# A change to a kernel

A Trainium2 kernel in raw Bass. Each change is traced through the code before it is run; then its result is given, and at the end why.

## The inputs

From the reference program:

~~~python
kernel_name = 'mk_sandwich_d1_jaxref_r8_afa092'
_drawn_inputs = setup_inputs
def setup_inputs(seed: int=0):
    np.random.seed(seed)
    _w = jnp.asarray
    def _L0_attn_setup():
        import jax, jax.numpy as jnp
        import numpy as np
        B, S, E, H = (4, 512, 128, 16)
        D = E // H
        def _phi(x):
            return jax.nn.elu(x) + 1.0
        key = jax.random.key(seed)
        k1, k2, k3 = jax.random.split(key, 3)
        x = jax.random.normal(k1, (B, S, E), dtype=jnp.float32)
        W_qkv = jax.random.normal(k2, (E, 3 * E), dtype=jnp.float32) * E ** (-0.5)
        b_qkv = jnp.zeros((3 * E,), dtype=jnp.float32)
        W_proj = jax.random.normal(k3, (E, E), dtype=jnp.float32) * E ** (-0.5)
        b_proj = jnp.zeros((E,), dtype=jnp.float32)
        return {'x': x, 'W_qkv': W_qkv, 'b_qkv': b_qkv, 'W_proj': W_proj, 'b_proj': b_proj}
    _L0_attn_in = _L0_attn_setup()
    def _L0_ffn_setup():
        import jax, jax.numpy as jnp
        import numpy as np
        EPS = 1e-05
        LN_EPS = 1e-05
        NUM_EXPERTS = 8
        TOP_K = 2
        HIDDEN = 128
        INTER = 256
        def _swiglu(x, wg, wu, wd):
            return jax.nn.silu(x @ wg) * (x @ wu) @ wd
        key = jax.random.key(seed)
        ks = jax.random.split(key, 10)
        B, S, H, I, E = (8, 512, HIDDEN, INTER, NUM_EXPERTS)
        std_h = 1.0 / np.sqrt(H)
        std_i = 1.0 / np.sqrt(I)
        return {'x': jax.random.normal(ks[0], (B, S, H), dtype=jnp.float32), 'ln_scale': jnp.ones((H,), dtype=jnp.float32), 'ln_bias': jnp.zeros((H,), dtype=jnp.float32), 'gate_w': jax.random.normal(ks[1], (E, H), dtype=jnp.float32) * 0.01, 'Wg': jax.random.normal(ks[2], (E, H, I), dtype=jnp.float32) * std_h, 'Wu': jax.random.normal(ks[3], (E, H, I), dtype=jnp.float32) * std_h, 'Wd': jax.random.normal(ks[4], (E, I, H), dtype=jnp.float32) * std_i, 'sWg': jax.random.normal(ks[5], (H, I), dtype=jnp.float32) * std_h, 'sWu': jax.random.normal(ks[6], (H, I), dtype=jnp.float32) * std_h, 'sWd': jax.random.normal(ks[7], (I, H), dtype=jnp.float32) * std_i}
    _L0_ffn_in = _L0_ffn_setup()
    _d = {'L0_attn_x': _L0_attn_in['x'], 'L0_attn_W_qkv': _L0_attn_in['W_qkv'], 'L0_attn_b_qkv': _L0_attn_in['b_qkv'], 'L0_attn_W_proj': _L0_attn_in['W_proj'], 'L0_attn_b_proj': _L0_attn_in['b_proj'], 'L0_ffn_ln_scale': _L0_ffn_in['ln_scale'], 'L0_ffn_ln_bias': _L0_ffn_in['ln_bias'], 'L0_ffn_gate_w': _L0_ffn_in['gate_w'], 'L0_ffn_Wg': _L0_ffn_in['Wg'], 'L0_ffn_Wu': _L0_ffn_in['Wu'], 'L0_ffn_Wd': _L0_ffn_in['Wd'], 'L0_ffn_sWg': _L0_ffn_in['sWg'], 'L0_ffn_sWu': _L0_ffn_in['sWu'], 'L0_ffn_sWd': _L0_ffn_in['sWd']}
    _x0 = _d['L0_attn_x']
    _d['L0_attn_x'] = jax.random.normal(jax.random.fold_in(jax.random.key(seed), 1), (8, 1024, 128), dtype=_x0.dtype)
    del _x0
    return _d
def setup_inputs(seed=0):
    import zlib
    import numpy as np
    out = dict(_drawn_inputs(seed))
    spreads = {'L0_attn_b_qkv': (0.0, 0.1),
     'L0_attn_b_proj': (0.0, 0.1),
     'L0_ffn_ln_scale': (1.0, 0.2),
     'L0_ffn_ln_bias': (0.0, 0.1)}
    factors = {}
    for name, (base, spread) in spreads.items():
        noise = np.random.default_rng([zlib.crc32(name.encode()), seed]).standard_normal(out[name].shape)
        drawn = base * np.exp(spread * noise) if base else spread * noise
        out[name] = jnp.asarray(drawn.astype(out[name].dtype))
    for name, factor in factors.items():
        out[name] = (out[name] * factor).astype(out[name].dtype)
    return out
~~~

## The kernel

This version passes the check below. Parts that the changes do not touch are left out, as marked.

~~~python
import concourse.bass as bass
from concourse import mybir
from contextlib import ExitStack
P = 128
E = 128
B, S = 8, 1024
NT = S // P
HEADS, D = 16, 8
INTER = 256
IC = INTER // P
NE = 8
TOK = B * S
CAP = TOK + P
ROW = E + 16
UNITS = 2 * TOK // P + NE
SLOTS = NE * CAP + NE * P
PADS = 2 * (NE * P + NE * P)
SLOTS_C = 4
LANES = 4
PAIRS_FIRST = 4
C_ADD_AT = (11, 12)
POOL_ADDS = 6
C_GROUPS = ((0, 2, 8), (2, 2, 8), (4, 2, 8), (6, 1, 5), (7, 1, 5))
QU = 8
GROUPS = UNITS // QU
HALF = QU // 2
LN_EPS = 1e-5
EPS = 1e-5
SHIFT = 17
X_STATS_AT = (16, 18, 19, 21, 22, 24, 25, 27)
PHI_AT = (15, 17, 20, 23, 26, 28, 31)
WEIGHTS_AT = (17, 19, 22, 23, 26, 27, 29)
ROUTER_AT = (50, 51, 52, 53, 54, 55, 56, 57, 58, 59, 60, 61, 62, 63, 64, 65, 66)
PRODUCTS_AT = (46, 53, 64, 72)
SLOTS_AT = (67, 68, 69, 70)
RANK_AT = 4
SETUP_AT = (12, 13, 14, 15, 16, 17, 18, 19, 20, 21, 22, 23)
FIRST_XNORM = 4
STAGES = 7
LATE = 2
LATE_EARLY = 3
LATE_EARLY_AT = (17, 27)
COUNT_AT = 5
TABLE_AT = 4
PACK_AT = 5
XNT_AT = 6
Q_AT = 6
XN_AT = 5
KEEP = 2 * NT * E + NT
def program(nc, x, w_qkv, b_qkv, w_proj, b_proj, ln_scale, ln_bias, gate_w, wg, wu, wd, swg, swu, swd, out):
    f32, f32r, bf16, i32 = mybir.dt.float32, mybir.dt.float32r, mybir.dt.bfloat16, mybir.dt.int32
    ALU, ACT, AX = mybir.AluOpType, mybir.ActivationFunctionType, mybir.AxisListType
    ds = bass.ds
    x_v = x.rearrange("b (p t) f -> b p (t f)", t=NT)
    out_v = out.rearrange("b (p t) f -> b p (t f)", t=NT)
    slots_dram = nc.dram_tensor("slots_dram", (SLOTS, ROW), f32, kind="Internal").ap()
    routed_dram = nc.dram_tensor("routed_dram", (2 * TOK + PADS, E), f32, kind="Internal").ap()
    routed_v = routed_dram[0:2 * TOK, :].rearrange("(b p t) f -> b p (t f)", b=B, p=P)
    ctx = ExitStack()
    with ctx:
        def sb(name, shape, dt=f32):
            return ctx.enter_context(nc.sbuf_tensor(name, shape, dt))
        def pb(name):
            return ctx.enter_context(nc.psum_tensor(name, [P, 512], f32))
        def sem(name):
            return ctx.enter_context(nc.semaphore(name))
# ... lines 67 to 87 left out
        minus1 = sb("minus1", [P, 1])
        rank_of = sb("rank_of", [P, NE])
        region = sb("region", [P, NE])
        tok2 = sb("tok2", [P, B * NT])
# ... lines 92 to 96 left out
        gu_stage = keep[:, B - 2:B, 0:NE // 2 * 2 * INTER]
        u_row = [sb(f"u_row{i}", [P, NT, ROW]) for i in range(2)]
        slot_i = [sb(f"slot_i{i}", [P, 2 * NT], i32) for i in range(2)]
        spare_rows = u_row[1]
        xn = sb("xn", [P, NT, E])
        xnT = sb("xnT", [P, S])
# ... lines 103 to 110 left out
        zr = sb("zr", [P, 2, 2, HEADS])
        nb_r = [sb(f"nb_r{i}", [P, 2 * NT]) for i in range(2)]
        uT = sb("uT", [P, S])
        st_a = sb("st_a", [P, NT, 6])
        st_r = [sb(f"st_r{i}", [P, 2 * NT, 6]) for i in range(2)]
        sum_a, gap_a, mean_a = (sb(f"{i}_a", [P, NT]) for i in ("sum", "gap", "mean"))
        sum_r, gap_r, mean_r, var_r = (sb(f"{i}_r", [P, 2 * NT]) for i in ("sum", "gap", "mean", "var"))
        ve_a, nt_a, r_a = (sb(f"{i}_a", [P, NT]) for i in ("ve", "nt", "r"))
        ve_r, nt_r = sb("ve_r", [P, 3 * NT]), sb("nt_r", [P, 3 * NT])
        r_r = [sb(f"r_r{i}", [P, 3 * NT]) for i in range(2)]
        r_4 = sb("r_4", [P, NT])
        ve = sb("ve", [P, 2 * NT])
        nt_ = sb("nt_", [P, 2 * NT])
        lg = sb("lg", [P, NT, NE])
        lg2 = sb("lg2", [P, NT, NE])
        cand = sb("cand", [P, NT, NE])
        oh1 = sb("oh1", [P, NT, NE])
        oh2 = sb("oh2", [P, NT, NE])
        oh_bf = sb("oh_bf", [P, NT, NE], bf16)
        total = sb("total", [P, NE])
        total_new = sb("total_new", [P, NE])
        total_bf = sb("total_bf", [P, NE], bf16)
        m1 = sb("m1", [P, NT])
        m2 = sb("m2", [P, NT])
        i1 = sb("i1", [P, NT])
        i2 = sb("i2", [P, NT])
        r_in = sb("r_in", [P, NT, NE + 1])
        r_exp = sb("r_exp", [P, NT, NE + 1])
        esum = sb("esum", [P, NT])
        den = sb("den", [P, NT])
        wden = sb("wden", [P, NT])
        pos = sb("pos", [P, NT, NE])
        slot_f = sb("slot_f", [P, 2 * NT])
        act_s = sb("act_s", [P, 2, 512])
        hid_s = sb("hid_s", [P, 2, 2, 512])
        act_g = sb("act_g", [P, 2, INTER])
        hid = sb("hid", [P, 2, INTER])
        hidT = sb("hidT", [P, 2, INTER])
        xb = u_row[0]
        yb = att
        xbT = [sb("xbT_hi", [P, 2, P], f32r), sb("xbT_lo", [P, 2, P], f32r)]
        yi = sb("yi", [P, QU], i32)
        other = sb("other", [P, QU])
        yw = sb("yw", [P, QU])
        cnt = sb("cnt", [P, NE])
# ... lines 156 to 181 left out
        bank_g = [pb("bank_g0"), pb("bank_g1")]
        bank_h = [pb("bank_h0"), pb("bank_h1")]
        ring = [bank_g[0], bank_h[0], bank_g[1], bank_h[1]]
        w_loaded, sw_loaded, ew_loaded = sem("w_loaded"), sem("sw_loaded"), sem("ew_loaded")
        x_loaded = [sem("x_loaded0"), sem("x_loaded1")]
        consts = sem("consts")
        spare_in = sem("spare_in")
        setup = sem("setup")
        setup_ps = sem("setup_ps")
        attn_ps, xnT_ps, q_ps, kv_ps, sum_ps = sem("attn_ps"), sem("xnT_ps"), sem("q_ps"), sem("kv_ps"), sem("sum_ps")
        uT_ps, logit_ps, rank_ps = sem("uT_ps"), sem("logit_ps"), sem("rank_ps")
        gu_ps, ht_ps, y_ps, xbT_ps = sem("gu_ps"), sem("ht_ps"), sem("y_ps"), sem("xbT_ps")
        cnt_ps = sem("cnt_ps")
        sgate_ps, sup_ps, sy_ps = sem("sgate_ps"), sem("sup_ps"), sem("sy_ps")
        xnT_sb, q_exp, kv_exp, uT_sb, r_done = sem("xnT_sb"), sem("q_exp"), sem("kv_exp"), sem("uT_sb"), sem("r_done")
        xbT_hi = sem("xbT_hi")
        ssilu, sy_sb = sem("ssilu"), sem("sy_sb")
        silu, ht_sb, y_sb = sem("silu"), sem("ht_sb"), sem("y_sb")
        y_normed = sem("y_normed")
        pool_added = sem("pool_added")
        norm_done = sem("norm_done")
        u_dve, u_act, xn_act = sem("u_dve"), sem("u_act"), sem("xn_act")
        logit_read, rank_read = sem("logit_read"), sem("rank_read")
        dve = sem("dve")
        sp_passed = sem("sp_passed")
        dve_passed, pool_passed = sem("dve_passed"), sem("pool_passed")
        att_sb, pq_sb, pk_sb, kvm_sb = sem("att_sb"), sem("pq_sb"), sem("pk_sb"), sem("kvm_sb")
        x1_done = sem("x1_done")
        r_ready, oh_ready, slots_ready, rc_ready = sem("r_ready"), sem("oh_ready"), sem("slots_ready"), sem("rc_ready")
        hid_sb, xbT_lo, yi_sb = sem("hid_sb"), sem("xbT_lo"), sem("yi_sb")
        w_split = sem("w_split")
        shid_sb = sem("shid_sb")
        pads_ready, table_ready = sem("pads_ready"), sem("table_ready")
        res_ready = sem("res_ready")
        lane_out = [sem("lane_out0"), sem("lane_out1"), sem("lane_out2"), sem("lane_out3")]
        pads_in = sem("pads_in")
        xb_in = [sem("xb_in0"), sem("xb_in1")]
        y_out = [sem("y_out0"), sem("y_out1")]
        stored = sem("stored")
        pair_in = [sem(f"pair_in{i}") for i in range(SLOTS_C)]
        pair_sum, pair_read = sem("pair_sum"), sem("pair_read")
        def of(b, n, k=0):
            return b * n + k
        def is_int(b):
            return isinstance(b, int)
        def pair(b):
            e = b % 2 * (NE // 2)
            return wgu[b % SLOTS_C // 2][:, e:e + NE // 2, :].bitcast(f32).rearrange("p e n -> p (e n)").rearrange("p (t c n) -> p t c n", c=2, n=E)
        def late(b):
            return is_int(b) and b >= B - LATE
        def uT_at(b):
            return xnT if is_int(b) and b == B - 1 else uT
        def kept(b, a, z):
            return keep[:, ds(b, 1), a:z].rearrange("p b n -> p (b n)")
        def schedule(step):
            for s in range(B + 2):
                step(s, s % 2)
        def has(b):
            return not is_int(b) or 0 <= b < B
        block = ctx.enter_context(nc.Block())
        @block.sync
        def _(sp):
            def load_x(b):
                if b >= 2:
                    sp.wait_ge(x_loaded[b % 2], 16 * (b // 2))
                sp.dma_start(kept(b, 0, NT * E), x_v[b, :, :]).then_inc(x_loaded[b % 2], 16)
            load_x(0)
            sp.dma_start(wqkv[:, :], w_qkv).then_inc(w_loaded, 16)
# ... lines 250 to 282 left out
            def load_unit(n, i):
                row = sp.value_load(unit_row[0:1, ds(n, 1)], min_val=0, max_val=SLOTS - P)
                sp.dma_start(xb[:, i, :], slots_dram[ds(row, P), :]).then_inc(xb_in[i // HALF], 16)
            for i in range(QU):
                load_unit(i, i)
            with sp.Fori(1, GROUPS) as j:
                for i in range(QU):
                    if i % HALF == 0:
                        sp.wait_ge(yi_sb, of(j, 2, i // HALF - 1))
                        sp.sem_inc(sp_passed, 1)
                    sp.wait_ge(xbT_ps, of(j, QU, i - QU + 1))
                    load_unit(j * QU + i, i)
            def load_pair(b):
                if b >= SLOTS_C:
                    sp.wait_ge(pair_read, b - SLOTS_C + 1)
                sp.dma_start(pair(b).rearrange("p t c n -> p (t c n)"), routed_v[b, :, :]).then_inc(pair_in[b % SLOTS_C], 16)
            def store(b):
                if b < POOL_ADDS:
                    sp.wait_ge(pool_added, b + 1)
                else:
                    sp.wait_ge(res_ready, b - POOL_ADDS + 1)
                sp.dma_start(out_v[b, :, :], kept(b, 0, NT * E)).then_inc(stored, 16)
            for i in range(2):
                sp.wait_ge(y_out[i], 16 * HALF * GROUPS)
# ... lines 307 to 314 left out
        def _(pool):
            g = nc.gpsimd
            n = [0]
            def link(ins):
                n[0] += 1
                ins.then_inc(setup, 1)
            link(g.memset(ident[:, :], 0.0))
            link(g.memset(ones[:, :], 1.0))
# ... lines 323 to 354 left out
            for stage, (hi, lo) in halves:
                g.tensor_tensor(lo, stage, hi.bitcast(f32), ALU.subtract).then_inc(w_split, 1)
            def scatter(k, par):
                pool.wait_ge(slots_ready, k + 1)
                for i in range(2 * NT):
                    t, c = divmod(i, 2)
                    if i % LANES == 0:
                        if k < B - 1 and (k or i):
                            for lane in lane_out:
                                pool.wait_ge(lane, 16 * (k * (2 * NT // LANES) + i // LANES))
                        pool.sem_inc(pool_passed, 1)
                    g.indirect_dma_start(slots_dram, bass.IndirectOffsetOnAxis(ap=slot_i[par][:, c * NT + t:c * NT + t + 1], axis=0),
                                         u_row[par][:, t, :], None).then_inc(lane_out[i % LANES], 16)
            for k in range(B):
                scatter(k, k % 2)
            def scatter_y(n_, i, half):
                pool.wait_ge(y_sb, n_ + 1)
                pool.wait_ge(yi_sb, half)
                pool.sem_inc(pool_passed, 1)
                g.indirect_dma_start(routed_dram, bass.IndirectOffsetOnAxis(ap=yi[:, i:i + 1], axis=0), yb[:, i, :], None).then_inc(y_out[i // HALF], 16)
# ... lines 375 to 377 left out
            def add_pair(b):
                pool.wait_ge(pair_in[b % SLOTS_C], 16 * (b // SLOTS_C + 1))
                pool.sem_inc(pool_passed, 1)
                g.tensor_tensor(pair(b)[:, :, 0, :], pair(b)[:, :, 0, :], pair(b)[:, :, 1, :], ALU.add).then_inc(pair_sum, 1)
            def add_x1(b):
                pool.wait_ge(y_normed, b + 1)
                g.tensor_tensor(kept(b, 0, NT * E), kept(b, 0, NT * E), kept(b, NT * E, 2 * NT * E), ALU.add).then_inc(pool_added, 1)
            for b in range(PAIRS_FIRST):
                add_pair(b)
# ... lines 387 to 391 left out
        def _(pe):
# ... lines 393 to 397 left out
            def attn(k, uses):
                pe.wait_ge(kvm_sb, of(k, 1, 1))
                pe.wait_ge(pq_sb, of(k, 2, 2))
                for i in uses:
                    if i < 2:
                        pe.wait_ge(pk_sb, of(k, 4, 4))
                    else:
                        pe.wait_ge(att_sb, of(k, 4, i - 1))
                    for h in range(2):
                        t = 2 * i + h
                        last = mm(bank_p[i % 2][:, 256 * h:256 * h + E + HEADS], pqT[:, t * P:(t + 1) * P], kvm[:, :], start=True, stop=True)
                    last.then_inc(attn_ps, 1)
            def transpose_xn(f):
                pe.wait_ge(xn_act, of(f, 1, 1))
                for i in range(2):
                    if has(f - 2):
                        if i == 0:
                            pe.wait_ge(uT_sb, of(f, 2, -2))
                        else:
                            pe.wait_ge(rank_read, f - 1)
                    elif has(f - 1):
                        if i == 0:
                            pe.wait_ge(kvm_sb, f)
                        else:
                            pe.wait_ge(xnT_sb, 2 * f)
                    for t in range(4 * i, 4 * i + 4):
                        last = nc.tensor.transpose(bank_t[i][:, (t % 4) * P:(t % 4 + 1) * P], xn[:, t, :], ident[:, :])
                    last.then_inc(xnT_ps, 1)
            def queries(f):
                for i in range(2):
                    pe.wait_ge(xnT_sb, of(f, 2, i + 1))
                    if not is_int(f) or f > 0:
                        pe.wait_ge(att_sb, of(f, 4, i - 1))
                    mm(bank_p[i][:, :], bias_bf[:, 0:E], ones_bf[:, :], start=True, stop=False)
                    mm(bank_p[i][:, :], wqkv[:, 0:E], xnT[:, i * 512:(i + 1) * 512], start=False, stop=True).then_inc(q_ps, 1)
            def keys_values(f):
                for i in range(4):
                    if i < 2:
                        pe.wait_ge(pq_sb, of(f, 2, i + 1))
                    else:
                        pe.wait_ge(pk_sb, of(f, 4, i - 1))
                    for h in range(2):
                        t = 2 * i + h
                        o = bank_p[i % 2][:, 256 * h:256 * h + 256]
                        mm(o, ones_bf[:, 0:P], bias_bf[:, E:3 * E], start=True, stop=False)
                        last = mm(o, xnT[:, t * P:(t + 1) * P], wqkv[:, E:3 * E], start=False, stop=True)
                    last.then_inc(kv_ps, 1)
                for t in range(NT):
                    if t % 2 == 0:
                        pe.wait_ge(pk_sb, of(f, 4, t // 2 + 1))
                    last = mm(bank_t[0][:, 0:E + 1], pk[:, t, :], v1[:, t, :], start=t == 0, stop=t == NT - 1)
                last.then_inc(sum_ps, 1)
            def shared(m, par, stage):
                half = 1 if stage in (3, 5, 6) else 0
                H = m * 2 + half
                k = par * 2 + half
                first = is_int(m) and m == 0 and half == 0
                def gate_up(c, which):
                    bank = ring[(k + 2 * c + which) % 4]
                    last = mm(bank[:, :], swgu[:, which * INTER + c * P:which * INTER + (c + 1) * P], uT_at(m)[:, half * 512:(half + 1) * 512], start=True, stop=True)
                    last.then_inc(sup_ps if which else sgate_ps, 1)
                if stage in (0, 3):
                    pe.wait_ge(uT_sb, of(m, 2, half + 1))
                    if half:
                        pe.wait_ge(shid_sb, of(m, 4, 1))
                    gate_up(0, 0)
                if stage in (1, 3):
                    if half:
                        pe.wait_ge(ssilu, of(m, 4, 2))
                    gate_up(0, 1)
                if stage in (2, 5):
                    gate_up(1, 0)
                    if not first:
                        pe.wait_ge(sy_sb, of(m, 2, half))
                    gate_up(1, 1)
                if stage in (4, 6):
                    pe.wait_ge(shid_sb, of(m, 4, 2 * half + 2))
                    for t in range(4):
                        for c in range(IC):
                            last = mm(ring[k % 4][:, t * P:(t + 1) * P], hid_s[:, half, c, t * P:(t + 1) * P], swdn[:, c * E:(c + 1) * E], start=c == 0, stop=c == IC - 1)
                    last.then_inc(sy_ps, 1)
            def transpose_u(k, par, uses):
                for i in uses:
                    pe.wait_ge(u_act if i else u_dve, of(k, 1, 1))
                    if i == 1 and has(k + 1):
                        pe.wait_ge(kvm_sb, of(k, 1, 2))
                    for t in range(4 * i, 4 * i + 4):
                        last = nc.tensor.transpose(bank_t[1 - i][:, (t % 4) * P:(t % 4 + 1) * P], u_row[par][:, t, 0:E], ident[:, :])
                    last.then_inc(uT_ps, 1)
            def logits(k):
                for t in range(NT):
                    if t % 4 == 0:
                        pe.wait_ge(uT_sb, of(k, 2, t // 4 + 1))
                    last = mm(bank_t[1][:, t * NE:(t + 1) * NE], uT_at(k)[:, t * P:(t + 1) * P], gate_c[:, :], start=True, stop=True)
                last.then_inc(logit_ps, 1)
            def ranks(m):
                pe.wait_ge(oh_ready, of(m, 1, 1))
                o = bank_t[1]
                oh = oh_bf[:, :, :].rearrange("p t e -> p (t e)")
                mm(o[:, 64:128], tri[:, :], oh, start=True, stop=False)
                for s in range(1, NT):
                    mm(o[:, 64 + s * NE:128], ones_bf[:, 0:P], oh[:, 0:(NT - s) * NE], start=False, stop=False)
                mm(o[:, 64:128], ones_bf[:, 0:P], total_bf[:, :].unsqueeze(1).to_broadcast([P, NT, NE]), start=False, stop=True).then_inc(rank_ps, 1)
            def step(s, par):
                m = s - 1
# ... lines 503 to 525 left out
            def late_stages(a, z):
                for i in range(a, z):
                    shared(B - LATE + i // STAGES, (B - LATE + i // STAGES) % 2, i % STAGES)
                    if i == COUNT_AT:
                        pe.wait_ge(oh_ready, B + 1)
                        mm(bank_t[0][:, 0:NE], ones_bf[:, 0:P], total_bf[:, :], start=True, stop=True).then_inc(cnt_ps, 1)
# ... lines 532 to 542 left out
            def load_pack(j):
                pe.reg_load(pack_reg, unit_pack[0:1, ds(j, 1)])
            def group_experts():
                at = {i: 3 * (i if i >= 0 else QU + 2 + i) for i in range(-2, QU)}
                number = pe.snap(pack_reg, min_val=0, max_val=(1 << 3 * (QU + 2)) - 1)
                return {i: ((number >> at[i]) & (NE - 1)).with_bounds(min_val=0, max_val=NE - 1) for i in at}
            def transpose_x(j, i):
                if i % HALF == 0:
                    pe.wait_ge(xb_in[i % QU // HALF], (j + i // QU) * 16 * HALF + 16 * HALF)
                nc.tensor.transpose(bank_t[i % 2][:, 0:E], xb[:, i % QU, 0:E], ident[:, :]).then_inc(xbT_ps, 1)
            def hid_t(n_, i):
                pe.wait_ge(hid_sb, n_ + 1)
                for c in range(IC):
                    last = nc.tensor.transpose(bank_h[i][:, c * P:(c + 1) * P], hid[:, i, c * P:(c + 1) * P], ident[:, :])
                last.then_inc(ht_ps, 1)
            def down(n_, i, e):
                pe.wait_ge(ht_sb, n_ + 1)
                for c in range(IC):
                    last = mm(bank_h[i][:, INTER:INTER + E], hidT[:, i, c * P:(c + 1) * P], wdn[:, ds(e, 1), c * E:(c + 1) * E].rearrange("p e n -> p (e n)"),
                              start=c == 0, stop=c == IC - 1)
                last.then_inc(y_ps, 1)
            def group(j, first, final):
                e = group_experts()
                for i in range(QU):
# ... lines 567 to 570 left out
                    for a, b_ in ((1, 0), (0, 0), (0, 1)):
                        last = mm(bank_g[i % 2][:, :], xbT[a][:, i % 2, :], wgu[b_][:, ds(e[i], 1), :].rearrange("p e n -> p (e n)"), start=a == 1, stop=b_ == 1)
                    last.then_inc(gu_ps, 1)
                    if i == PACK_AT and not final:
                        load_pack(j + 1)
# ... lines 576 to 582 left out
            NJ = GROUPS
# ... lines 584 to 591 left out
        def _(act):
            A = nc.scalar.activation
            def xnT_of(f):
                for i in range(2):
                    act.wait_ge(xnT_ps, of(f, 2, i + 1))
                    A(xnT[:, i * 512:(i + 1) * 512], bank_t[i][:, :], ACT.Copy).then_inc(xnT_sb, 1)
            def exps(f):
                for i in range(2):
                    act.wait_ge(q_ps, of(f, 2, i + 1))
                    A(q_e[:, i, :], bank_p[i][:, :], ACT.Exp, bias=minus1[:, 0:1]).then_inc(q_exp, 1)
                for i in range(4):
                    act.wait_ge(kv_ps, of(f, 4, i + 1))
                    o = bank_p[i % 2][:, :].rearrange("p (h n) -> p h n", h=2)
                    A(v1[:, 2 * i:2 * i + 2, 0:E], o[:, :, E:2 * E], ACT.Copy)
                    A(k_e[:, i % 2, :, :], o[:, :, 0:E], ACT.Exp, bias=minus1[:, 0:1]).then_inc(kv_exp, 1)
            def silu_of(n_, i):
                act.wait_ge(gu_ps, n_ + 1)
                A(act_g[:, i, :], bank_g[i][:, 0:INTER], ACT.Silu).then_inc(silu, 1)
            def ht_of(n_, i):
                act.wait_ge(ht_ps, n_ + 1)
                A(hidT[:, i, :], bank_h[i][:, 0:INTER], ACT.Copy).then_inc(ht_sb, 1)
            def u_of(k, par):
                act.wait_ge(norm_done, of(k, 1, 3))
                for t in range(NT // 2, NT):
                    ins = A(u_row[par][:, t, 0:E], kept(k, t * E, (t + 1) * E), ACT.Identity, bias=nb_r[par][:, t:t + 1], scale=r_r[par][:, NT + t:NT + t + 1])
                ins.then_inc(u_act, 1)
            def xn_of(f, par):
                act.wait_ge(norm_done, of(f, 1, 1))
                for t in range(NT):
                    ins = A(xn[:, t, :], kept(f, t * E, (t + 1) * E), ACT.Identity, bias=nb_r[par][:, NT + t:NT + t + 1], scale=r_r[par][:, 2 * NT + t:2 * NT + t + 1])
                ins.then_inc(xn_act, 1)
            def router_exp(m):
                act.wait_ge(r_ready, of(m, 1, 1))
                A(r_exp[:, :, :], r_in[:, :, :], ACT.Exp).then_inc(r_done, 1)
            def uT_of(k, i):
                act.wait_ge(uT_ps, of(k, 2, i + 1))
                A(uT_at(k)[:, i * 512:(i + 1) * 512], bank_t[1 - i][:, :], ACT.Copy).then_inc(uT_sb, 1)
            def step(s, par):
                if has(s - 2) and not late(s - 2):
                    router_exp(s - 2)
                if has(s):
                    exps(s)
                k = s - 1
                if is_int(s) and s == B:
                    late_stages(0, LATE_EARLY)
                if has(k):
                    u_of(k, 1 - par)
# ... lines 639 to 656 left out
            def shared(m, par, stage):
                half = 1 if stage in (3, 5, 6) else 0
                k = par * 2 + half
                if stage in (0, 2, 3, 5):
                    c = 1 if stage in (2, 5) else 0
                    act.wait_ge(sgate_ps, of(m, 4, 2 * half + c + 1))
                    if not (is_int(m) and m == 0 and half == 0):
                        act.wait_ge(shid_sb, of(m, 4, 2 * half + c - 1))
                    A(act_s[:, c, :], ring[(k + 2 * c) % 4][:, :], ACT.Silu).then_inc(ssilu, 1)
                if stage in (4, 6):
                    act.wait_ge(sy_ps, of(m, 2, half + 1))
                    A(kept(m, (NT + 4 * half) * E, (NT + 4 * half + 4) * E), ring[k % 4][:, :], ACT.Copy).then_inc(sy_sb, 1)
            def late_stages(a, z):
                for i in range(a, z):
                    shared(B - LATE + i // STAGES, (B - LATE + i // STAGES) % 2, i % STAGES)
# ... lines 672 to 675 left out
            def x_hi(n_, i):
                act.wait_ge(xbT_ps, n_ + 1)
                A(xbT[0][:, i, :], bank_t[i][:, 0:E], ACT.Copy).then_inc(xbT_hi, 1)
            def y_of(n_, i, j, first):
                act.wait_ge(y_ps, n_ + 1)
                if not first:
                    act.wait_ge(y_out[i // HALF], (j - (1 if i >= QU - 2 else 0)) * 16 * HALF)
                A(yb[:, i, :], bank_h[i % 2][:, INTER:INTER + E], ACT.Copy, scale=yw[:, i:i + 1]).then_inc(y_sb, 1)
            def unit(j, i, first, y_first):
                n_ = j * QU + i
                x_hi(n_ + 1, (i + 1) % 2)
                silu_of(n_, i % 2)
                if not first or i >= 2:
                    y_of(n_ - 2, (i - 2) % QU, j, y_first)
                if not first or i >= 1:
                    ht_of(n_ - 1, (i - 1) % 2)
# ... lines 692 to 699 left out
            J = GROUPS - 1
# ... lines 701 to 708 left out
            for g, (first, batches, act_tiles) in enumerate(C_GROUPS):
                act.wait_ge(rc_ready, g + 1)
                for h in range(batches):
                    for t in range(act_tiles):
                        y = kept(first + h, (NT + t) * E, (NT + t + 1) * E)
                        at = slice(h * NT + t, h * NT + t + 1)
                        ins = A(y, y, ACT.Identity, bias=shift[:, g % 2, at], scale=r_c[:, g % 2, at])
                    ins.then_inc(y_normed, 1)
        @block.vector
        def _(dv):
            v = nc.vector
            base, n = [0], [0]
            def inc(ins):
                n[0] += 1
                ins.then_inc(dve, 1)
                return n[0]
            def wait(k=None):
                dv.wait_ge(dve, base[0] + (n[0] if k is None else k))
            def link(ins):
                inc(ins)
                wait()
# ... lines 730 to 756 left out
            def tile_stats(src, st):
                for t in range(NT):
                    k = inc(v.bn_stats(st(t), src(t)))
                    if t < NT - 1:
                        yield
                return k
# ... lines 763 to 802 left out
            def phi(f):
                for i in range(2):
                    dv.wait_ge(q_exp, of(f, 2, i + 1))
                    v.scalar_tensor_tensor(out=pqT[:, i * 512:(i + 1) * 512], in0=q_e[:, i, :], scalar=1.0, in1=bank_p[i][:, :],
                                           op0=ALU.min, op1=ALU.max).then_inc(pq_sb, 1)
                    yield
                for i in range(4):
                    dv.wait_ge(kv_exp, of(f, 4, i + 1))
                    v.scalar_tensor_tensor(out=pk[:, 2 * i:2 * i + 2, :], in0=k_e[:, i % 2, :, :], scalar=1.0,
                                           in1=bank_p[i % 2][:, :].rearrange("p (h n) -> p h n", h=2)[:, :, 0:E],
                                           op0=ALU.min, op1=ALU.max).then_inc(pk_sb, 1)
                    yield
                dv.wait_ge(sum_ps, of(f, 1, 1))
# ... lines 816 to 819 left out
            def hidden(n_, i):
                dv.wait_ge(silu, n_ + 1)
                v.tensor_tensor(hid[:, i, :], act_g[:, i, :], bank_g[i][:, INTER:2 * INTER], ALU.mult).then_inc(hid_sb, 1)
            def products(m, par):
                for half in range(2):
                    for c in range(2):
                        count = of(m, 4, 2 * half + c + 1)
                        dv.wait_ge(ssilu, count)
                        dv.wait_ge(sup_ps, count)
                        if not (is_int(m) and m == 0):
                            dv.wait_ge(sy_ps, of(m, 2, half - 1))
                        v.tensor_tensor(hid_s[:, half, c, :], act_s[:, c, :], ring[(par * 2 + half + 2 * c + 1) % 4][:, :], ALU.mult).then_inc(shid_sb, 1)
                        yield
            def attention(f):
                for i in range(4):
# ... lines 835 to 842 left out
                    for h in range(2):
                        last = v.tensor_tensor(att[:, 2 * i + h, :].rearrange("p (h m) -> p h m", m=D), a[:, h, 0:E].rearrange("p (h m) -> p h m", m=D),
                                               zr[:, i % 2, h, :].unsqueeze(2).to_broadcast([P, HEADS, D]), ALU.mult)
                    last.then_inc(att_sb, 1)
                    yield
                dv.wait_ge(att_sb, of(f, 4, 4))
            def residual(k, par):
                x1 = kept(k, 0, NT * E).rearrange("p (t n) -> p t n", n=E)
                for t in range(NT):
                    last = v.scalar_tensor_tensor(out=x1[:, t, :], in0=att[:, t, :], scalar=r_a[:, t:t + 1], in1=kept(k, t * E, (t + 1) * E), op0=ALU.mult, op1=ALU.add)
                    if t < NT - 1:
                        yield
                last.then_inc(x1_done, 1)
                v.scalar_tensor_tensor(out=kept(k, 2 * NT * E, KEEP), in0=mean_a[:, :], scalar=-0.5, in1=r_a[:, :], op0=ALU.mult, op1=ALU.mult)
                yield
                dv.wait_ge(x1_done, of(k, 1, 1))
                dv.sem_inc(dve_passed, 1)
                yield from tile_stats(lambda t: x1[:, t, :], lambda t: st_r[par][:, t, :])
            def x_stats(g, par):
                dv.wait_ge(x_loaded[par], (g - par) * 8 + 16)
                dv.sem_inc(dve_passed, 1)
                yield from tile_stats(lambda t: kept(g, t * E, (t + 1) * E), lambda t: st_r[par][:, NT + t, :])
                yield
            def norms(k, g, par):
                a, z = (0 if k is not None else NT), (2 * NT if g is not None else NT)
                yield from moments(st_r[par][:, a:z, :], mean_r[:, a:z], sum_r[:, a:z], gap_r[:, a:z], var_r[:, a:z], 0.0, n[0])
                c = inc(v.tensor_scalar(ve_r[:, NT + a:NT + z], var_r[:, a:z], LN_EPS, None, ALU.add))
                if k is not None:
                    c = inc(v.tensor_scalar(ve_r[:, 0:NT], var_r[:, 0:NT], 1.0 + LN_EPS, LN_EPS * LN_EPS, ALU.mult, ALU.add))
                yield
                wait(c)
                at = slice(a if k is not None else NT + a, NT + z)
                yield from rsqrt(r_r[par][:, at], ve_r[:, at], nt_r[:, at])
                if is_int(k) and k == 1:
                    dv.wait_ge(spare_in, 16)
                    dv.wait_ge(w_split, 4)
                if k is not None and (not is_int(k) or k >= 2):
                    for lane in lane_out:
                        dv.wait_ge(lane, 16 * (2 * NT // LANES) * (k - 1))
                    dv.sem_inc(dve_passed, 1)
                v.scalar_tensor_tensor(out=nb_r[par][:, a:z], in0=mean_r[:, a:z], scalar=-0.5, in1=r_r[par][:, NT + a:NT + z], op0=ALU.mult, op1=ALU.mult).then_inc(norm_done, 1)
                yield
            def u_rows(k, par):
                c = inc(v.tensor_tensor(r_4[:, :], ve_r[:, NT:2 * NT], r_r[par][:, NT:2 * NT], ALU.mult))
                yield
                wait(c)
                inc(v.tensor_tensor(r_4[:, :], r_4[:, :], r_r[par][:, 0:NT], ALU.mult))
                dv.wait_ge(norm_done, of(k, 1, 3))
                dv.sem_inc(dve_passed, 1)
                for t in range(NT // 2):
                    last = v.tensor_scalar(u_row[par][:, t, 0:E], kept(k, t * E, (t + 1) * E), r_r[par][:, NT + t:NT + t + 1], nb_r[par][:, t:t + 1], ALU.mult, ALU.add)
                    if t < NT // 2 - 1:
                        yield
                last.then_inc(u_dve, 1)
                yield
            def att_norm(f):
                k = yield from tile_stats(lambda t: att[:, t, :], lambda t: st_a[:, t, :])
                yield from moments(st_a[:, :, :], mean_a[:, :], sum_a[:, :], gap_a[:, :], ve_a[:, :], E * LN_EPS, k)
                yield from rsqrt(r_a[:, :], ve_a[:, :], nt_a[:, :])
            def bc(a):
                return a.unsqueeze(2).to_broadcast([P, NT, NE])
            def per_e(a):
                return a.unsqueeze(1).to_broadcast([P, NT, NE])
            total_at = [0]
            def router(m, par):
                dv.wait_ge(logit_ps, of(m, 1, 1))
                c = inc(v.tensor_tensor(lg[:, :, :], bank_t[1][:, 0:NT * NE].rearrange("p (t e) -> p t e", e=NE), bc(r_4[:, :]), ALU.mult))
                yield
                wait(c)
                v.tensor_tensor(lg[:, :, :], lg[:, :, :], per_e(gate_b[:, :]), ALU.add).then_inc(logit_read, 1)
                yield
                dv.wait_ge(logit_read, of(m, 1, 1))
                c = inc(v.tensor_reduce(m1[:, :], lg[:, :, :], AX.X, ALU.max))
                yield
                wait(c)
                c = inc(v.tensor_tensor(cand[:, :, :], lg[:, :, :], bc(m1[:, :]), ALU.is_equal))
                yield
                wait(c)
                c = inc(v.tensor_tensor(cand[:, :, :], cand[:, :, :], per_e(rank_of[:, :]), ALU.mult))
                yield
                wait(c)
                c = inc(v.tensor_reduce(i1[:, :], cand[:, :, :], AX.X, ALU.max))
                yield
                wait(c)
                c = inc(v.tensor_tensor(oh1[:, :, :], per_e(rank_of[:, :]), bc(i1[:, :]), ALU.is_equal))
                yield
                wait(c)
                c = inc(v.scalar_tensor_tensor(out=lg2[:, :, :], in0=oh1[:, :, :], scalar=-3e38, in1=lg[:, :, :], op0=ALU.mult, op1=ALU.add))
                yield
                wait(c)
                c = inc(v.tensor_reduce(m2[:, :], lg2[:, :, :], AX.X, ALU.max))
                yield
                wait(c)
                v.tensor_tensor(r_in[:, :, 0:NE], lg[:, :, :], bc(m1[:, :]), ALU.subtract)
                v.tensor_tensor(r_in[:, :, NE], m2[:, :], m1[:, :], ALU.subtract).then_inc(r_ready, 1)
                yield
                c = inc(v.tensor_tensor(cand[:, :, :], lg2[:, :, :], bc(m2[:, :]), ALU.is_equal))
                yield
                wait(c)
                c = inc(v.tensor_tensor(cand[:, :, :], cand[:, :, :], per_e(rank_of[:, :]), ALU.mult))
                yield
                wait(c)
                c = inc(v.tensor_reduce(i2[:, :], cand[:, :, :], AX.X, ALU.max))
                yield
                wait(c)
                c = inc(v.tensor_tensor(oh2[:, :, :], per_e(rank_of[:, :]), bc(i2[:, :]), ALU.is_equal))
                yield
                wait(c)
                v.tensor_tensor(oh_bf[:, :, :], oh1[:, :, :], oh2[:, :, :], ALU.add).then_inc(oh_ready, 1)
                yield
                v.tensor_scalar(u_row[par][:, :, E + 1], i1[:, :], -1.0, float(NE), ALU.mult, ALU.add)
                v.tensor_copy(u_row[par][:, :, E], tok2[:, ds(m * NT, NT)])
                yield
                dv.wait_ge(oh_ready, of(m, 1, 1))
                total_at[0] = inc(v.tensor_reduce(total_new[:, :], oh_bf[:, :, :].rearrange("p t e -> p e t"), AX.X, ALU.add))
                yield
            def weights(m, par):
                dv.wait_ge(r_done, of(m, 1, 1))
                c = inc(v.tensor_reduce(esum[:, :], r_exp[:, :, 0:NE], AX.X, ALU.add))
                yield
                wait(c)
# ... lines 964 to 971 left out
                wait(c)
                v.tensor_copy(u_row[par][:, :, E + 2], wden[:, :])
                yield
                v.scalar_tensor_tensor(out=u_row[par][:, :, E + 3], in0=r_exp[:, :, NE], scalar=-1.0, in1=wden[:, :], op0=ALU.add, op1=ALU.mult).then_inc(slots_ready, 1)
                yield
            def slots(m, par):
                dv.wait_ge(rank_ps, of(m, 1, 1))
                wait(total_at[0])
                v.tensor_tensor(pos[:, :, :], bank_t[1][:, 64:128].rearrange("p (t e) -> p t e", e=NE), per_e(region[:, :]), ALU.add).then_inc(rank_read, 1)
                c = inc(v.tensor_tensor(total[:, :], total[:, :], total_new[:, :], ALU.add))
                yield
                wait(c)
                inc(v.tensor_copy(total_bf[:, :], total[:, :]))
                inc(v.tensor_tensor(oh1[:, :, :], oh1[:, :, :], pos[:, :, :], ALU.mult))
                c = inc(v.tensor_tensor(oh2[:, :, :], oh2[:, :, :], pos[:, :, :], ALU.mult))
                yield
                wait(c)
                inc(v.tensor_reduce(slot_f[:, 0:NT], oh1[:, :, :], AX.X, ALU.add))
                c = inc(v.tensor_reduce(slot_f[:, NT:2 * NT], oh2[:, :, :], AX.X, ALU.add))
                yield
                wait(c)
                inc(v.tensor_copy(slot_i[par][:, :], slot_f[:, :]))
                yield
            def main(s, par):
                if has(s - 1):
                    yield from residual(s - 1, 1 - par)
                    yield from norms(s - 1, s + 1 if has(s + 1) else None, 1 - par)
                    yield from u_rows(s - 1, 1 - par)
                if has(s):
                    yield from attention(s)
                    yield from att_norm(s)
            def x_first(g, par):
                yield from x_stats(g, par)
                yield from norms(None, g, par)
                if g == 1:
                    yield from x_stats(g + 1, 1 - par)
            def nothing():
                return iter(())
            def table():
# ... lines 1011 to 1028 left out
                wait(c)
                c = inc(v.tensor_reduce(cum[:, :], tl8[:, :, :], AX.X, ALU.add))
                yield
                wait(c)
# ... lines 1033 to 1119 left out
            def x_lo(n_, i):
                dv.wait_ge(xbT_hi, n_ + 1)
                v.tensor_tensor(xbT[1][:, i, :], bank_t[i][:, 0:E], xbT[0][:, i, :].bitcast(f32), ALU.subtract).then_inc(xbT_lo, 1)
            def tails(j, h, first):
                u = slice(h * HALF, (h + 1) * HALF)
# ... lines 1125 to 1162 left out
            def c_stats(g):
                first, batches, _ = C_GROUPS[g]
                for b in range(first, first + batches):
                    dv.wait_ge(pair_sum, b + 1)
                    shared = kept(b, NT * E, 2 * NT * E).rearrange("p (t n) -> p t n", n=E)
                    v.tensor_tensor(shared, shared, pair(b)[:, :, 0, :], ALU.add).then_inc(pair_read, 1)
                dv.wait_ge(pair_read, first + batches)
                dv.sem_inc(dve_passed, 1)
                yield from stats(lambda t: kept(first + t // NT, (NT + t % NT) * E, (NT + t % NT + 1) * E), st_c, mv_c, ve[:, 0:batches * NT], batches * NT)
            def c_scale(g):
                first, batches, _ = C_GROUPS[g]
                n_t = batches * NT
                r, z = r_c[:, g % 2, 0:n_t], shift[:, g % 2, 0:n_t]
                yield from rsqrt(r, ve[:, 0:n_t], nt_[:, 0:n_t])
                c = inc(v.tensor_tensor(z, mv_c[:, 0:n_t, 0], r, ALU.mult))
                yield
                wait(c)
                z = z.rearrange("p (b t) -> p b t", b=batches)
                v.tensor_tensor(z, keep[:, first:first + batches, 2 * NT * E:KEEP], z, ALU.subtract).then_inc(rc_ready, 1)
                yield
            def c_norm(g):
                first, batches, act_tiles = C_GROUPS[g]
                dv.wait_ge(rc_ready, g + 1)
                for h in range(batches):
                    for t in range(act_tiles, NT):
                        y = kept(first + h, (NT + t) * E, (NT + t + 1) * E)
                        at = slice(h * NT + t, h * NT + t + 1)
                        inc(v.tensor_scalar(y, y, r_c[:, g % 2, at], shift[:, g % 2, at], ALU.mult, ALU.add))
            def c_add(g, k):
                first, batches, _ = C_GROUPS[g]
                for b in range(first, first + batches):
                    wait(k)
                    dv.wait_ge(y_normed, b + 1)
                    v.tensor_tensor(kept(b, 0, NT * E), kept(b, 0, NT * E), kept(b, NT * E, 2 * NT * E), ALU.add).then_inc(res_ready, 1)
                    yield
            normed = None
# ... lines 1199 to 1213 left out
_INS = ['L0_attn_x', 'L0_attn_W_qkv', 'L0_attn_b_qkv', 'L0_attn_W_proj', 'L0_attn_b_proj', 'L0_ffn_ln_scale',
        'L0_ffn_ln_bias', 'L0_ffn_gate_w', 'L0_ffn_Wg', 'L0_ffn_Wu', 'L0_ffn_Wd', 'L0_ffn_sWg', 'L0_ffn_sWu', 'L0_ffn_sWd']
def kernel(**inputs):
# ... lines 1217 to 1222 left out
    for name in _INS:
        a = _np.ascontiguousarray(inputs[name])
        arrays[f"in_{name}"] = a
        args.append(nc.dram_tensor(f"in_{name}", a.shape, _mybir.dt.from_np(a.dtype), kind="ExternalInput").ap())
    args.append(nc.dram_tensor("out_dram", (B, S, E), _mybir.dt.float32, kind="ExternalOutput").ap())
# ... lines 1228 to 1231 left out
~~~

## The check

Each version is built for the chip and then run in the instruction-level simulator with its race detector on. The run must end, and the outputs must be finite and agree with the reference within bounds. A version can fail by a data race, a semaphore race, a deadlock, NaN or inf, wrong values, a read of memory that it has not written, or a refusal by the build. The simulator fills memory that was never written with NaN and refuses most reads of bytes that still belong to an earlier tile. The race detector takes semaphore waits and drains, with what follows from them, as order. Queue order serves between TensorE's matmuls and transposes, except in the row-tile case below; on another engine it does not order a compute instruction's write after an earlier compute instruction's read, whatever the distance. It also counts as data races, when nothing orders them, two engines on one PSUM bank and 32-partition quadrant, reads included; two matmuls from different row tiles of one tiling mode into one bank and quadrant; and two Pool instructions in which different Q7 cores both read or both write the same 16 partitions, the cores being counted from each operand's start partition. A wait on an engine's compute instruction covers its earlier compute instructions. Most reads of SBUF or PSUM bytes last written under another tensor's name are refused, padding included.

## Change 1, to the kernel above

~~~diff
--- before.py
+++ after.py
@@ -30,9 +30,9 @@
 X_STATS_AT = (16, 18, 19, 21, 22, 24, 25, 27)
 PHI_AT = (15, 17, 20, 23, 26, 28, 31)
 WEIGHTS_AT = (17, 19, 22, 23, 26, 27, 29)
-ROUTER_AT = (50, 51, 52, 53, 54, 55, 56, 57, 58, 59, 60, 61, 62, 63, 64, 65, 66)
-PRODUCTS_AT = (46, 53, 64, 72)
-SLOTS_AT = (67, 68, 69, 70)
+ROUTER_AT = (47, 48, 49, 50, 51, 52, 53, 54, 55, 56, 57, 58, 59, 60, 61, 62, 63)
+PRODUCTS_AT = (43, 50, 61, 69)
+SLOTS_AT = (64, 65, 66, 67)
 RANK_AT = 4
 SETUP_AT = (12, 13, 14, 15, 16, 17, 18, 19, 20, 21, 22, 23)
 FIRST_XNORM = 4
@@ -131,7 +131,6 @@
         total_new = sb("total_new", [P, NE])
         total_bf = sb("total_bf", [P, NE], bf16)
         m1 = sb("m1", [P, NT])
-        m2 = sb("m2", [P, NT])
         i1 = sb("i1", [P, NT])
         i2 = sb("i2", [P, NT])
         r_in = sb("r_in", [P, NT, NE + 1])
@@ -200,7 +199,7 @@
         y_normed = sem("y_normed")
         pool_added = sem("pool_added")
         norm_done = sem("norm_done")
-        u_dve, u_act, xn_act = sem("u_dve"), sem("u_act"), sem("xn_act")
+        u_act, xn_act = sem("u_act"), sem("xn_act")
         logit_read, rank_read = sem("logit_read"), sem("rank_read")
         dve = sem("dve")
         sp_passed = sem("sp_passed")
@@ -478,7 +477,7 @@
                     last.then_inc(sy_ps, 1)
             def transpose_u(k, par, uses):
                 for i in uses:
-                    pe.wait_ge(u_act if i else u_dve, of(k, 1, 1))
+                    pe.wait_ge(u_act, of(k, 2, i + 1))
                     if i == 1 and has(k + 1):
                         pe.wait_ge(kvm_sb, of(k, 1, 2))
                     for t in range(4 * i, 4 * i + 4):
@@ -612,9 +611,10 @@
                 A(hidT[:, i, :], bank_h[i][:, 0:INTER], ACT.Copy).then_inc(ht_sb, 1)
             def u_of(k, par):
                 act.wait_ge(norm_done, of(k, 1, 3))
-                for t in range(NT // 2, NT):
+                for t in range(NT):
                     ins = A(u_row[par][:, t, 0:E], kept(k, t * E, (t + 1) * E), ACT.Identity, bias=nb_r[par][:, t:t + 1], scale=r_r[par][:, NT + t:NT + t + 1])
-                ins.then_inc(u_act, 1)
+                    if t % 4 == 3:
+                        ins.then_inc(u_act, 1)
             def xn_of(f, par):
                 act.wait_ge(norm_done, of(f, 1, 1))
                 for t in range(NT):
@@ -886,14 +886,7 @@
                 c = inc(v.tensor_tensor(r_4[:, :], ve_r[:, NT:2 * NT], r_r[par][:, NT:2 * NT], ALU.mult))
                 yield
                 wait(c)
-                inc(v.tensor_tensor(r_4[:, :], r_4[:, :], r_r[par][:, 0:NT], ALU.mult))
-                dv.wait_ge(norm_done, of(k, 1, 3))
-                dv.sem_inc(dve_passed, 1)
-                for t in range(NT // 2):
-                    last = v.tensor_scalar(u_row[par][:, t, 0:E], kept(k, t * E, (t + 1) * E), r_r[par][:, NT + t:NT + t + 1], nb_r[par][:, t:t + 1], ALU.mult, ALU.add)
-                    if t < NT // 2 - 1:
-                        yield
-                last.then_inc(u_dve, 1)
+                r4_at[0] = inc(v.tensor_tensor(r_4[:, :], r_4[:, :], r_r[par][:, 0:NT], ALU.mult))
                 yield
             def att_norm(f):
                 k = yield from tile_stats(lambda t: att[:, t, :], lambda t: st_a[:, t, :])
@@ -903,9 +896,10 @@
                 return a.unsqueeze(2).to_broadcast([P, NT, NE])
             def per_e(a):
                 return a.unsqueeze(1).to_broadcast([P, NT, NE])
-            total_at = [0]
+            total_at, r4_at = [0], [0]
             def router(m, par):
                 dv.wait_ge(logit_ps, of(m, 1, 1))
+                wait(r4_at[0])
                 c = inc(v.tensor_tensor(lg[:, :, :], bank_t[1][:, 0:NT * NE].rearrange("p (t e) -> p t e", e=NE), bc(r_4[:, :]), ALU.mult))
                 yield
                 wait(c)
@@ -915,10 +909,11 @@
                 c = inc(v.tensor_reduce(m1[:, :], lg[:, :, :], AX.X, ALU.max))
                 yield
                 wait(c)
-                c = inc(v.tensor_tensor(cand[:, :, :], lg[:, :, :], bc(m1[:, :]), ALU.is_equal))
-                yield
-                wait(c)
-                c = inc(v.tensor_tensor(cand[:, :, :], cand[:, :, :], per_e(rank_of[:, :]), ALU.mult))
+                gaps = r_in[:, :, 0:NE]
+                c = inc(v.tensor_tensor(gaps, lg[:, :, :], bc(m1[:, :]), ALU.subtract))
+                yield
+                wait(c)
+                c = inc(v.scalar_tensor_tensor(out=cand[:, :, :], in0=gaps, scalar=0.0, in1=per_e(rank_of[:, :]), op0=ALU.is_equal, op1=ALU.mult))
                 yield
                 wait(c)
                 c = inc(v.tensor_reduce(i1[:, :], cand[:, :, :], AX.X, ALU.max))
@@ -927,16 +922,13 @@
                 c = inc(v.tensor_tensor(oh1[:, :, :], per_e(rank_of[:, :]), bc(i1[:, :]), ALU.is_equal))
                 yield
                 wait(c)
-                c = inc(v.scalar_tensor_tensor(out=lg2[:, :, :], in0=oh1[:, :, :], scalar=-3e38, in1=lg[:, :, :], op0=ALU.mult, op1=ALU.add))
-                yield
-                wait(c)
-                c = inc(v.tensor_reduce(m2[:, :], lg2[:, :, :], AX.X, ALU.max))
-                yield
-                wait(c)
-                v.tensor_tensor(r_in[:, :, 0:NE], lg[:, :, :], bc(m1[:, :]), ALU.subtract)
-                v.tensor_tensor(r_in[:, :, NE], m2[:, :], m1[:, :], ALU.subtract).then_inc(r_ready, 1)
-                yield
-                c = inc(v.tensor_tensor(cand[:, :, :], lg2[:, :, :], bc(m2[:, :]), ALU.is_equal))
+                c = inc(v.scalar_tensor_tensor(out=lg2[:, :, :], in0=oh1[:, :, :], scalar=-3e38, in1=gaps, op0=ALU.mult, op1=ALU.add))
+                yield
+                wait(c)
+                v.tensor_reduce(r_in[:, :, NE], lg2[:, :, :], AX.X, ALU.max).then_inc(r_ready, 1)
+                yield
+                dv.wait_ge(r_ready, of(m, 1, 1))
+                c = inc(v.tensor_tensor(cand[:, :, :], lg2[:, :, :], bc(r_in[:, :, NE]), ALU.is_equal))
                 yield
                 wait(c)
                 c = inc(v.tensor_tensor(cand[:, :, :], cand[:, :, :], per_e(rank_of[:, :]), ALU.mult))
~~~

### Trace

1. The diff, in order.
- `ROUTER_AT`, `PRODUCTS_AT` and `SLOTS_AT` each move 3 earlier.
- The buffer `m2` and the semaphore `u_dve` go.
- `transpose_u` waits on `u_act` at `of(k, 2, i + 1)`.
- `u_of` on ScalarE writes all 8 tiles of `u_row[par]` and increments `u_act` at t = 3 and t = 7.
- `u_rows` on VectorE loses its four tile writes, the wait on `norm_done`, one `dve_passed` increment and 3 yields. It records `r4_at[0]`.
- `router` waits for `r4_at[0]` and stores `lg - m1` in `r_in[:, :, 0:NE]` early. It tests equality with 0.0, builds `lg2` from the gaps, and reduces straight into `r_in[:, :, NE]`.

2. `u_act` values. For k = 0, t = 3 gives 1 and t = 7 gives 2; PE waits for 1 and 2. For k = 3, the waits are 7 and 8. For k = 7, they are 15 and 16. One engine makes all the increments, in a strict FIFO, so each value has one meaning.

3. Are the inputs of tiles 0..3 ready on ScalarE? `act.wait_ge(norm_done, of(k, 1, 3))` needs k + 3. `x_first(0)` and `x_first(1)` give 2, and `norms(k, ...)` gives k + 3. The increment sits on the `nb_r` write, after the `r_r` work and after `x1_done` was waited for. Both operands and `kept(k, ...)` are complete.

4. Is `u_row[par]` free? For k = 2, VectorE waits for each lane at `16 * 4 * 1`, which is all of batch 0's scatters, before the `norm_done` instruction. For k = 7 the value is 16 * 4 * 6 = 384, batches 0..5. For k = 1 it waits for `spare_in`, the user of `spare_rows`, and for `w_split`. ScalarE inherits all of it through `norm_done`. PE's reads of batch k - 2 precede its `uT_ps`, which ScalarE waited for in `uT_of`. Columns E and above are different bytes.

5. Could the first half's transposes now deadlock? They depend on ScalarE, where `u_of(k)` follows `exps(s)`, and at s = 8 also `late_stages(0, LATE_EARLY)`. Trouble arises if PE issues `transpose_u(k, par, (0,))` before `keys_values(s)` or before the early late stages. PE's `step` is left out. The old code constrains it, however: `u_dve` came from `u_rows`, after `norms`. `phi` ends at position 31 with a wait on `sum_ps`, and `attention(s)` starts right after `u_rows`. Main's known yields before `norms` number 15, and `moments` and `rsqrt` (left out) lie between. Old router position 50 falls well into or after attention, so `u_rows` plausibly lies beyond 31. PE therefore had to issue `keys_values(s)` before waiting on `u_dve`, or the passing version would have hung.

6. The same at s = 8. `LATE_EARLY_AT = (17, 27)` places two products in VectorE's order before `u_rows(7)`, and both wait for `sup_ps` from stages 0..2. PE had to issue those stages before its old wait on `u_dve`. ScalarE's `late_stages(0, 3)` needs those and, through `shid_sb`, VectorE's earlier products of batch 5. No cycle follows from the printed lines.

7. Is bank_t[1] free for `transpose_u` half 0? With a following batch, `queries(s)` waits for `xnT_sb` at 2s + 2. At k = 7 there is no new xn, and the bank's last reader is VectorE in `slots(6)`. The old `u_dve` came later on VectorE. Now `u_act` follows `norm_done` of `norms(7)`, also later than `slots(6)`, and a wait covers earlier instructions. PE keeps the order.

8. What did the removed `dv.wait_ge(norm_done, ...)` cover on VectorE? It covered the `nb_r` instruction, which reads `mean_r` and `r_r`. The next `norms` rewrites `mean_r`, and queue order does not serve for that. In `u_rows`, the first `r_4` multiply is issued after the `nb_r` instruction, and `wait(c)` on it covers that instruction. VectorE no longer reads `nb_r` for u rows. The removed `dve_passed` increment has no printed waiter.

9. Does `r_4` reach the router? The writer is `r4_at[0] = inc(...)`, and the reader follows `wait(r4_at[0])`. At new position 47 the generator `u_rows(s-1)` has run in main, since it lost 3 yields and the router moved by 3. The value is set before it is used. Reuse by the next `u_rows` follows the router's own `wait(c)`.

10. `nb_r[par]` and `r_r[par]` are rewritten in `norms(k + 2)`. Is ScalarE done with columns 0..3? Before that, `router(k)` waited for `logit_ps`, behind both `uT_sb` halves, hence behind `u_act`. Order holds.

11. `r_in` is now written six router slices earlier. Has ScalarE's `router_exp(m - 1)` read it? `weights(m - 1)` begins with `dv.wait_ge(r_done, of(m, 1, 1))` for its own m. `WEIGHTS_AT` runs 17..29, ahead of the new write at position 50. Where the late batches' weights are placed is left out; the old `r_in` write needed the same order. Closed as far as shown.

12. Inside the router: gaps are written, counted, then waited for before `cand` and `lg2` read them. `r_ready` is on the reduce into `r_in[:, :, NE]`, so ScalarE's wait for m + 1 covers the gaps too. VectorE waits for `r_ready` at m + 1 before `bc(r_in[:, :, NE])`. `cand` is rewritten only after the `i1` reduce was waited for. All operands are SBUF fp32 with three dimensions, row step 9 elements; the partition comes from dim 0, as the Trainium skill's SBUF page demands.

13. Values. `lg - m1` is 0.0 exactly where `lg == m1`. `lg2` holds about -3e38 at the winner, finite in fp32, and the gap elsewhere. The maximum of rounded differences equals the rounded `m2 - m1`, so ScalarE gets the same numbers. Could two different second candidates round to one gap? Only when under an ulp of the gap apart; `i2` then still names one expert by its rank. That is too rare among 8192 tokens to expect.

14. Generator length. The old router has 17 yields for 17 positions; the new one has 16. The last write, `total_new`, is reached at the 16th position, 62. The 17th call meets an exhausted generator. The weaver is left out, but `nothing()` returns `iter(())` as a stand-in, so exhausted iterators look tolerated. `slots` starts at 64, after `total_at[0]` is set, and `oh_ready` comes no later relative to the products.

15. Weighing: no fault is found. The riskiest access is ScalarE's new write of tiles 0..3 of `u_row[par]`, closed by `act.wait_ge(norm_done, of(k, 1, 3))` behind the lane waits. The remaining doubt is PE's unseen issue order, which the old `u_dve` dependence confines. The forecast is that the version passes.

Verdict before the run: it passes the check (chance of passing: 85 in 100).

### Result

The version passed the check. It also gave the right result on a Trainium2 chip.

## Why change 1 passed

A near version failed with a data race:

~~~text
RaceCondition: Single-core race (core 0)
READ(r_4) without proper synchronization with prior op WRITE(r_4) which is DVE instruction #1030, but this READ is only synchronized with DVE instructions through #1029.
Prior Instruction I-5872 : DVE TensorTensor wait:S[dve]>=733 out=[dt.float32@r_4_set:[[8, 128], [1, 8]]] in=[dt.float32@r_4_set:[[8, 128], [1, 8]], dt.float32@r_r1_set:[[24, 128], [1, 8]]] op=AluOpType.mult  update:S[dve]++1
Current Instruction I-5874 : DVE TensorTensor wait:S[logit_ps]>=8 out=[dt.float32@lg_set:[[64, 128], [1, 64]]] in=[dt.float32@bank_t1_set:[[512, 128], [1, 64]], dt.float32@r_4_set:[[8, 128], [1, 8], [0, 8]]] op=AluOpType.mult  update:S[dve]++1
~~~

From that version to this one:

~~~diff
--- before.py
+++ after.py
@@ -31,7 +31,7 @@
 PHI_AT = (15, 17, 20, 23, 26, 28, 31)
 WEIGHTS_AT = (17, 19, 22, 23, 26, 27, 29)
-ROUTER_AT = (50, 51, 52, 53, 54, 55, 56, 57, 58, 59, 60, 61, 62, 63, 64, 65, 66)
-PRODUCTS_AT = (46, 53, 64, 72)
-SLOTS_AT = (67, 68, 69, 70)
+ROUTER_AT = (47, 48, 49, 50, 51, 52, 53, 54, 55, 56, 57, 58, 59, 60, 61, 62, 63)
+PRODUCTS_AT = (43, 50, 61, 69)
+SLOTS_AT = (64, 65, 66, 67)
 RANK_AT = 4
 SETUP_AT = (12, 13, 14, 15, 16, 17, 18, 19, 20, 21, 22, 23)
@@ -887,5 +887,5 @@
                 yield
                 wait(c)
-                inc(v.tensor_tensor(r_4[:, :], r_4[:, :], r_r[par][:, 0:NT], ALU.mult))
+                r4_at[0] = inc(v.tensor_tensor(r_4[:, :], r_4[:, :], r_r[par][:, 0:NT], ALU.mult))
                 yield
             def att_norm(f):
@@ -897,7 +897,8 @@
             def per_e(a):
                 return a.unsqueeze(1).to_broadcast([P, NT, NE])
-            total_at = [0]
+            total_at, r4_at = [0], [0]
             def router(m, par):
                 dv.wait_ge(logit_ps, of(m, 1, 1))
+                wait(r4_at[0])
                 c = inc(v.tensor_tensor(lg[:, :, :], bank_t[1][:, 0:NT * NE].rearrange("p (t e) -> p t e", e=NE), bc(r_4[:, :]), ALU.mult))
                 yield
~~~

The easiest thing to break was `r_4`. In the kernel before the change, `last.then_inc(u_dve, 1)` followed the second `r_4` multiply on VectorE. PE waited for `u_dve` before transposing, so the router's wait on `logit_ps` also covered that multiply.

With the tiles moved to ScalarE, `u_act` leads back to VectorE only through `norm_done`, which precedes both `r_4` multiplies. The near version's message shows the gap. I-5872, which waits for `dve` at 733, writes `r_4`. I-5874 waits only for `logit_ps` at 8 and reads `r_4`, synchronized through #1029 while the write is #1030.

The value 8 is the last batch. `has(k + 1)` is false there, so `transpose_u` has no `kvm_sb` wait, and `main` runs no attention after `u_rows`. Later VectorE work likely supplied the order for earlier batches.

This version records `r4_at[0] = inc(...)` and issues `wait(r4_at[0])` before the read. The deciding rule is that VectorE issue order does not order a read after a write. The message shows it, and the Trainium skill's VectorE page says DRAIN does not make a same-engine read-after-write safe. The gaps written early into `r_in` are counted in `dve` and waited for before each VectorE reader.

The trace in hindsight. The forecast was right. Step 9 decided it, by naming the `r_4` writer, the router's read and `wait(r4_at[0])`. It did not say that the removed `u_dve` chain had carried this order, nor that the last batch is the exposed one. One detail is false: step 12 says that all operands have three dimensions and a row step of 9 elements, but only the `r_in` slices have the step of 9, `lg`, `cand` and `lg2` have 8, and the output of the reduce into `r_in[:, :, NE]` has two dimensions. Its conclusion stands. Recounted: 15 yields before `norms`, 384 for the lanes at k = 7, and 17 old against 16 new router yields. Steps 5, 6, 9, 11 and 14 leaned on the left-out `step` and weaving code. The pass settles their doubts about deadlock, late weights and the exhausted generator for this schedule. Step 13's rarity claim about equal gaps was a guess; the outputs agreed in the check and on the chip.

To carry over. When work and its semaphore move from VectorE to another engine, list every earlier VectorE read or write that the old increment also covered, and check that a wait or an explicit drain still orders each later conflicting access, testing the last batch separately.
